# A change to a kernel

A Trainium2 kernel in raw Bass. Each change is traced through the code before it is run; then its result is given, and at the end why.

## The inputs

From the reference program:

~~~python
kernel_name = 'mk_gnn_preln_d4_gnn_r8_e872c0'
~~~

The reference program's inputs, by name, type and shape:

~~~text
x: float32 [12500, 64]
src: int32 [400000]
dst: int32 [400000]
edge_attr_32: float32 [400000, 32]
L0_gnn_W1: float32 [128, 64]
L0_gnn_b1: float32 [64]
L0_gnn_W2: float32 [64, 64]
L0_gnn_b2: float32 [64]
L1_gnn_W1_l: float32 [64, 128]
L1_gnn_b1: float32 [128]
L1_gnn_W1_r: float32 [64, 128]
L1_gnn_W2_l: float32 [128, 64]
L1_gnn_b2: float32 [64]
L1_gnn_W2_r: float32 [128, 64]
L2_gnn_W1: float32 [96, 128]
L2_gnn_b1: float32 [128]
L2_gnn_W2: float32 [128, 64]
L2_gnn_b2: float32 [64]
L2_gnn_W3: float32 [128, 128]
L2_gnn_b3: float32 [128]
L2_gnn_W4: float32 [128, 64]
L2_gnn_b4: float32 [64]
~~~

## The kernel

This version passes the check below. Parts that the changes do not touch are left out, as marked.

~~~python
import numpy as np
import concourse.bass as bass
from concourse import mybir
from contextlib import ExitStack
F32 = mybir.dt.float32
BF16 = mybir.dt.bfloat16
I32 = mybir.dt.int32
I16 = mybir.dt.int16
U8 = mybir.dt.uint8
F16 = mybir.dt.float16
ALU = mybir.AluOpType
ACT = mybir.ActivationFunctionType
AX = mybir.AxisListType.X
PART = 128
NODES, D = 12500, 64
EDGES, DE = 400000, 32
HID = 128
TILES = EDGES // PART
BLOCKS = -(-NODES // PART)
# ... lines 20 to 24 left out
ITERS = -(-(TILES + BLOCKS - 1) // UNROLL)
# ... lines 26 to 29 left out
MAP_CHUNKS = MAPPED // PART
STEP_COLS = MAPPED + UNROLL
CLERKS = 125
GRAINS = 16
PARTS_G = 15
CH = 7
CHUNKS = BLOCKS // CH
CH_N = CH * PART
# ... lines 38 to 42 left out
GROUP = 2
SLOT_G = 8
HALF_G = SLOT_G // 2
GROUP_COLS = 256
HOT = GROUP * BLOCKS
WIN_STEP = GRAINS
WINDOW = PART
WINDOWS = -(-(EDGES // WIN_STEP + 1) // 16) * 16
# ... lines 51 to 56 left out
BATCH = 4
MAP_BATCHES = -(-MAP_CHUNKS // BATCH)
MAP_FIRST = 3 * BATCH
PER_CLERK = CHUNKS * PARTS_G
TILE_WORDS = 2 * PART + 1
HALF_B = BLOCKS // 2
# ... lines 63 to 75 left out
SPAN_BLOCKS = 2 * SRC_G
STRIPS = 7
FIRST_B = (0, 4 * SPAN_BLOCKS)
COUNT_B = (4 * SPAN_BLOCKS, BLOCKS - 4 * SPAN_BLOCKS)
# ... lines 80 to 88 left out
RUN_PAIRS = 14
RUN = RUN_PAIRS * PAIRS_E
WIDE_SLOTS = RUN // SLOT_E
LAST_FIRST = NODES_PAD - PART
WIN_EARLY = 25
# ... lines 94 to 100 stand in the diff
    ctx = ExitStack()
    with ctx:
        def sb(name, shape, dt=F32, stack=ctx):
            return stack.enter_context(nc.sbuf_tensor(name, shape, dt))
        def dram(name, shape, dt=F32):
# ... lines 106 to 108 left out
        OTHER_BRANCH = {"l3_unit": "sum_sum", "l3_sum": "sum_added", "l3_part": "sum_oh", "l3_node": "z_staged",
# ... lines 110 to 113 left out
                        "steps_stored": "ends_turned", "steps_turned": "adj_half0", "map_turned": "adj_half1", "map_done": "adj_half2",
# ... lines 115 to 120 left out
        def S(name):
            name = FINISHED[name][0] if name in FINISHED else OTHER_BRANCH.get(name, name)
            if name not in sems:
                sems[name] = ctx.enter_context(nc.semaphore(name))
            return sems[name]
        def earlier(name):
            return FINISHED[name][1] if name in FINISHED else 0
        adjacency = [dram(f"adjacency{k}", (BLOCKS, PART, COUNT_B[k] * PART), BF16) for k in range(2)]
# ... lines 129 to 141 left out
        h_sb = xh[:, 1, :, :]
# ... lines 143 to 155 left out
        ident = sb("ident", [PART, PART])
# ... lines 157 to 159 left out
        deg_inv = sb("deg_inv", [PART, BLOCKS])
# ... lines 161 to 185 left out
        def split(width, n):
            words = n * 3 * width // 2
            return big[:, ACC_WORDS:ACC_WORDS + words].bitcast(BF16).rearrange("p (g k f) -> p g k f", k=3, f=width)
        squares = big[:, 0:BLOCKS * D].rearrange("p (g f) -> p g f", f=D)
        rows0 = rows[:, :, :, :].rearrange("p s k f -> p (s k f)").rearrange("p (n k f) -> p n k f", n=DEPTH, f=D)
        ps = ctx.enter_context(nc.psum_tensor("ps", [PART, 8, 512], F32))
# ... lines 192 to 213 left out
        def prep_bufs(a):
# ... lines 215 to 218 left out
            return dict(ones=a("ones", [PART, PART]), upto=a("upto", [PART, PART]), twice=a("twice", [PART, PART]), odd=a("odd", [PART, 3, PART]),
                        first=a("first", [CLERKS, PER_CLERK], I32), high_i=a("high_i", [CLERKS, PER_CLERK], I32),
# ... lines 221 to 257 left out
        rows_w = rows[:, :, :, :].rearrange("p s k f -> p (s k f)")
        PAIR = dict(cat=rows_w[:, 0:2 * PART].rearrange("p (b f) -> p b f", b=2), catT=rows_w[:, 2 * PART:4 * PART],
                    h1T=rows_w[:, 4 * PART:6 * PART], sums=rows_w[:, 6 * PART:7 * PART].rearrange("p (b f) -> p b f", b=2),
                    spare=rows_w[:, 8 * PART:8 * PART + 2 * CH * D].rearrange("p (b g f) -> p b g f", b=2, f=D), z=squares)
        TURN = dict(hc=rows_w[:, 0:PART].rearrange("p (b f) -> p b f", b=2), hT=rows_w[0:D + 1, PART:3 * PART],
                    rst=rows_w[:, 3 * PART:5 * PART].rearrange("p (b f) -> p b f", b=2),
                    sums=rows_w[:, 5 * PART:6 * PART].rearrange("p (b f) -> p b f", b=2),
# ... lines 265 to 268 left out
        TAIL = dict(over=chunk_w(0), squares=chunk_w(1), spare=chunk_w(2), carry=small[:, 0, 0:D],
                    norm=rows_w[:, 3 * CH * D:3 * CH * D + 8 * CH].rearrange("p (b k g) -> p b k g", b=2, k=4))
        def l2_pre_bufs(a):
            return dict(hc=a("hc2", [PART, CH, D]), hT=a("hT2", [D + 1, CH_N]), rst=a("rst", [PART, CH, HID]))
        def l2_loop_bufs(a):
            return dict(oh=a("oh2", [PART, SLOTS, SLOT, PART]), ea=a("ea", [DE, SLOTS, SLOT, PART]),
                        act=a("act2", [PART, SLOTS, SLOT, HID]))
        def l2_part_bufs(a):
            return dict(part=a("l3_part", [PART, 2, 2, D]), norm=a("node_norm", [PART, 4, 2]), spare=a("node_spare", [PART, 2, D]))
        node_w = lambda at, words: big[:, (BLOCKS + 1) * HID + at:(BLOCKS + 1) * HID + at + words]
        strip_words = 2 * SRC_G * PART // 2
        NODE = dict(strip=node_w(0, 2 * strip_words).bitcast(BF16).rearrange("p (b o h j) -> p b o h j", b=2, o=2, j=PART),
# ... lines 281 to 285 left out
                    pieces=big[:, 0:(BLOCKS + 1) * HID].bitcast(BF16).rearrange("p (g w) -> p g w", w=2 * HID)[:, :, 0:3 * D])
        def l2_post_bufs(a):
            return dict(m=a("m2", [PART, 2, CH, HID]), hi=a("hi", [PART, 2, CH, D + 1]), mT=a("mT", [PART, CH_N]),
                        hT=a("hTi", [D + 1, CH_N]), gT=a("gT", [PART, CH_N]), squares=chunk_w(0),
                        spare=a("pieces_spare", [PART, CH, D]), norm=a("norm", [PART, 2, 4, CH]))
        with ExitStack() as l0_stack:
            kept = lambda name, shape, dt=F32: sb(name, shape, dt, l0_stack)
            GRP = code_bufs(kept)
            MP, L0 = stage(lambda a: (prep_bufs(a), l0_bufs(a)))
# ... lines 295 to 300 stand in the diff
            l3_sums = kept("l3_sums", [PART, BLOCKS, D])
            tail_strips = stage(lambda a: a("tail_strips", [PART, STRIPS - 2, 2, SRC_G, PART], BF16))
            L2E, L2N = l2_loop_bufs(kept), l2_part_bufs(kept)
        L2N["sums"] = l3_sums
# ... lines 305 to 307 left out
        L3 = dict(sums=rows[:, 0, 0, :].rearrange("p (b f) -> p b f", b=2))
        def bad_groups(eng):
            eng.wait_ge(S("bad_known"), 1)
            _, (bad,) = nc.values_load_multi_w_load_instructions(bad_row[0:1, 0:1], engines=[eng.engine], min_val=0,
                                                                 max_val=GROUPS + PART * (EVEN + HALF_B))
# ... lines 313 to 315 left out
        DENSE = {"l1a": 0, "l1b": 1, "l3": 2}
        def node_at(node, c, j):
            if j >= LAG:
                node(c - 1, j - LAG)
            elif j < NODE_STAGES - LAG:
# ... lines 321 to 372 left out
        def _(sp):
            sp.dma_start(MP["first"][:, :], A["grains"]).then_inc(S("grains_loaded"), 16)
# ... lines 375 to 411 left out
            with sp.Fori(0, CHUNKS // 2) as i:
                for b in range(2):
                    sp.wait_ge(S("q_staged"), i * 2 + b + 1)
                    chunk = bass.ds(i * (2 * CH_N) + b * CH_N, CH_N)
# ... lines 416 to 445 left out
            def store_part(b, part):
                if part == 0:
                    sp.wait_ge(S("l0_evac"), b * 16 + 16)
                half, count = part // 2, COUNT_B[part // 2] // 2
                first = part % 2 * count
# ... lines 451 to 504 left out
                         .to_broadcast([PART, D])).then_inc(S("carry_loaded"), 16)
            sp.dma_start(x_sb[:, 0:BLOCKS - 1, :],
                         A["x"][0:(BLOCKS - 1) * PART, :].rearrange(blocked, p=PART)).then_inc(S("x_loaded"), 16)
            sp.wait_ge(S("x_zeroed"), 2)
# ... lines 509 to 533 stand in the diff
                    skip_runtime_bounds_check_because="tile_row is clamped to TILES - 1 when it is made")
                if not isinstance(i, int) or i:
                    sp.wait_ge(S("l2_pre"), i * SLOTS + (s + 1 - SLOTS))
                for k in range(SLOT):
                    sp.dma_start(L2E["ea"][:, s, k, :], A["edge_attr_T"][bass.ds(tiles[k], 1), :, :]
                                 .rearrange("o f e -> (o f) e")).then_inc(S(f"l2_ea{s}"), 16)
            with sp.If(bad == 0):
                sp.dma_start(masks[:, 0, :].bitcast(I32), A["slot_first"].unsqueeze(0).to_broadcast([PART, EVEN_COLS // SLOT])
                             ).then_inc(S("ends_spread"), 16)
                adjacency_blocks("l1a")
                adjacency_blocks("l1b")
# ... lines 545 to 559 left out
                def strip(g, i, j, part, first):
                    n, half = j - 2, int(first * SPAN_BLOCKS >= FIRST_B[1])
                    if 0 <= n < UNITS:
                        w, group, v = unit_of(g, i, n, part)
                        sp.wait_ge(S("l3_unit"), w + 1)
                        load_strip(NODE["strip"][:, n % 2, :, :, :], half, group, v).then_inc(S(f"l3_strip{n % 2}"), 16)
# ... lines 566 to 584 left out
            with sp.Else():
# ... lines 586 to 593 left out
                sp.dma_start(h1_table.rearrange(blocked, p=PART), h_sb[:, :, :]).then_inc(S("sum_table"), 16)
# ... lines 595 to 612 left out
                sp.dma_start(h3_table.rearrange(blocked, p=PART), h_sb[:, :, :]).then_inc(S("sum_table"), 16)
                finish(sp)
        @block.gpsimd
        def _(pool):
# ... lines 617 to 641 left out
            def gathers(layer, table, width, turn=0):
                ready = turn * (ITERS + 1) * SLOTS
                with pool.Fori(0, ITERS) as i:
                    for s in range(SLOTS):
                        pool.wait_ge(S(f"{layer}_idx"), i * SLOTS + (ready + s + 1))
                        pool.sem_inc(S("pool_begun"), 1)
                        for k in range(SLOT):
                            nc.gpsimd.indirect_dma_start(
                                out=rows[:, s, k, 0:width], out_offset=None, in_=table,
                                in_offset=bass.IndirectOffsetOnAxis(idx[:, s, k:k + 1], 0)).then_inc(S(f"{layer}_rows{s}"), 16)
# ... lines 652 to 708 left out
            with pool.If(bad == 0):
                pool.wait_ge(S("adj_used"), 2 * 2 * BLOCKS)
# ... lines 711 to 731 left out
        def _(act):
            def indices(layer, i, s):
                nc.scalar.copy(idx[:, s, :], src_st[:, bass.ds(i * UNROLL + s * SLOT, SLOT)]).then_inc(S(f"{layer}_idx"), 1)
            def standard_deviation(layer):
                act.wait_ge(S("variance"), NORMS.index(layer) + 1)
# ... lines 737 to 769 left out
            def evac0(n, b, s, pair):
                act.wait_ge(S("l0_built"), n * 2 + pair + 1)
                at = s * (SLOT_G * GROUP) + pair * (HALF_G * GROUP)
# ... lines 773 to 845 left out
            def sums(layer):
                used = DENSE[layer] * ITERS * SLOTS
# ... lines 848 to 944 left out
            with act.Else():
# ... lines 946 to 948 left out
                for t in range(MAP_BATCHES):
                    act.wait_ge(S("map_turned"), t + 1)
                    width = min(BATCH, MAP_CHUNKS - t * BATCH) * PART
# ... lines 952 to 1010 left out
        def _(dve):
# ... lines 1012 to 1016 left out
            def broadcast(ap, shape):
                return ap.unsqueeze(len(shape) - 1).to_broadcast(shape)
# ... lines 1019 to 1059 left out
                link(vec.tensor_tensor_scan(MP["before"][:, 1:], MP["ones"][:, 0:BLOCKS], ps[:, 6, 0:BLOCKS], 0.0, ALU.mult, ALU.add))
# ... lines 1061 to 1075 left out
                link(vec.tensor_scalar(GRP["after"][0:HALF_B - 1, :], iota_p[0:HALF_B - 1, :], float(2 * PART), float(2 * PART), ALU.mult, ALU.add))
                vec.tensor_tensor(GRP["after"][0:HALF_B - 1, :], GRP["done"][:, :], GRP["after"][0:HALF_B - 1, :], ALU.is_lt)
# ... lines 1078 to 1107 left out
            def clear(layer, width, turn=0):
                vec.memset(big[:, 0:(BLOCKS + 1) * width], 0.0).then_inc(S(f"{layer}_cleared"), 1)
                dve.wait_ge(S(f"{layer}_cleared"), turn + 1)
# ... lines 1111 to 1120 left out
            def add_up(layer, width, i, s, bank, m):
                got = blocks_of(i, s)
                for k in range(SLOT):
                    target = acc(width)[:, bass.ds(got[k], 1), :].rearrange("p o f -> p (o f)")
                    vec.tensor_tensor(target, target, bank[:, k * width:(k + 1) * width], ALU.add).then_inc(S(f"{layer}_added"), 1)
                    dve.wait_ge(S(f"{layer}_added"), m * SLOT + k + 1)
# ... lines 1127 to 1140 left out
            def p_pieces(c, b):
# ... lines 1142 to 1145 left out
                pieces = [L0["pst"][:, b, :, k, :] for k in range(3)]
# ... lines 1147 to 1153 left out
            def group_rows(t):
                c, count = WIN_BATCHES[t]
                chunks, shape = slice(c, c + count), [PART, count, PART]
# ... lines 1157 to 1259 left out
            def ends_from_windows():
                at, pick = GRP["pick_at"], GRP["pick"]
# ... lines 1262 to 1293 left out
            def join_p(n, s, b):
# ... lines 1295 to 1299 left out
                pieces = L0E["rows_p"][:, s, :, :].rearrange("p (h j) (k f) -> p h j k f", h=2, k=3)
                vec.tensor_tensor(joined, pieces[:, :, :, 0, :], rows0[:, s, :, :].rearrange("p (h j) f -> p h j f", h=2), ALU.add).then_inc(S("l0_pre"), 1)
                dve.wait_ge(S("l0_pre"), n * 2 + 1)
                vec.tensor_tensor(joined, joined, pieces[:, :, :, 1, :], ALU.add).then_inc(S("l0_pre"), 1)
                dve.wait_ge(S("l0_pre"), n * 2 + 2)
                vec.tensor_tensor(joined, joined, pieces[:, :, :, 2, :], ALU.add).then_inc(S("l0_joined"), 1)
# ... lines 1306 to 1313 left out
            with dve.If(bad == 0):
# ... lines 1315 to 1330 left out
                looped = chain[0]
            chain[0] = chain[1]
            with dve.Else():
# ... lines 1334 to 1341 left out
                dve.sem_inc(S("dve_chain"), looped - chain[0])
            chain[0] = looped
            dve.sem_inc(S("dve_begun"), 1)
# ... lines 1345 to 1355 left out
            def centre1(c):
# ... lines 1357 to 1362 left out
                vec.tensor_reduce(norm[1], TAIL["squares"], AX, ALU.add).then_inc(S("l1a_variance"), 1)
# ... lines 1364 to 1369 left out
            def rest1(c):
                g = slice(c * CH, (c + 1) * CH)
                if c:
                    dve.wait_ge(S("piece"), 4 * c)
                dve.wait_ge(S("tail_top"), earlier("tail_top") + c + 1)
                vec.tensor_tensor(TAIL["spare"], h_sb[:, g, :], h_pieces[:, g, 0, 0:D], ALU.subtract).then_inc(S("tail_rest"), 1)
            def last1(c):
                g = slice(c * CH, (c + 1) * CH)
                dve.wait_ge(S("tail_mid"), earlier("tail_mid") + c + 1)
                vec.tensor_tensor(h_pieces[:, g, 2, 0:D], TAIL["spare"], h_pieces[:, g, 1, 0:D], ALU.subtract).then_inc(S("piece"), 4)
            def sums(layer, width):
# ... lines 1381 to 1389 left out
            def pieces_of(width, g, value, spare, count):
                t = split(width, BLOCKS)
                piece = [t[:, g, k, 0:D] for k in range(3)]
                for k, step in enumerate((
# ... lines 1394 to 1396 left out
                        lambda: vec.tensor_tensor(piece[2], spare, piece[1], ALU.subtract))):
                    step().then_inc(S("piece"), 1)
                    dve.wait_ge(S("piece"), count * 4 + k + 1)
            def block_sums(layer, width):
                with dve.Fori(0, HALF_B) as i:
                    for b in range(2):
                        dve.wait_ge(S("adj_used"), i * 4 + (DENSE[layer] * 2 * BLOCKS + 2 * b + 2))
                        vec.tensor_reduce(acc(width)[:, bass.ds(i * 2 + b, 1), :].rearrange("p o f -> p (o f)"),
                                          ps[:, b, 0:3 * width].rearrange("p (k f) -> p f k", k=3), AX, ALU.add
                                          ).then_inc(S("adj_summed"), 1)
                dve.wait_ge(S("adj_summed"), (DENSE[layer] + 1) * BLOCKS)
            h_pieces = split(D, BLOCKS)
# ... lines 1409 to 1418 left out
                rest1(c - 1)
                if c < CHUNKS:
                    centre1(c)
            last1(CHUNKS - 1)
            dve.wait_ge(S("piece"), 4 * CHUNKS)
            link(vec.memset(rows[:, :, :, D:D + 1], 1.0))
# ... lines 1425 to 1437 stand in the diff
                dve.wait_ge(S("l1_zy"), m + 1)
                zy = ps[:, 4, 0:4 * D].rearrange("p (b f) -> p b f", b=2)
                vec.tensor_copy(PAIR["z"][:, bass.ds(m * 2, 2), :], zy[:, :, 0:D])
                vec.tensor_tensor(h_sb[:, bass.ds(m * 2, 2), :], zy[:, :, D:2 * D],
                                  b2_row[:, :].unsqueeze(1).to_broadcast([PART, 2, D]), ALU.add).then_inc(S("l1_y"), 1)
            def update_pair(i):
                pair = bass.ds(i * 2, 2)
                x, norm, cen = x_sb[:, pair, :], [TURN["norm"][:, k, :] for k in range(4)], TURN["cen"]
                for b in range(2):
                    dve.wait_ge(S("adj_used"), i * 4 + (DENSE["l1b"] * 2 * BLOCKS + (4 if isinstance(i, int) and i == 0 else 2 * b + 2)))
                    vec.tensor_reduce(TURN["sums"][:, b, :], ps[:, b, 0:3 * D].rearrange("p (k f) -> p f k", k=3), AX, ALU.add
                                      ).then_inc(S("adj_summed"), 1)
                dve.wait_ge(S("adj_summed"), i * 2 + (DENSE["l1b"] * BLOCKS + 2))
                vec.tensor_tensor(TURN["sums"], TURN["sums"], broadcast(deg_inv[:, pair], [PART, 2, D]), ALU.mult).then_inc(S("l2_pair"), 1)
                vec.tensor_tensor(x, x, h_sb[:, pair, :], ALU.add).then_inc(S("l2_pair"), 1)
                dve.wait_ge(S("l2_pair"), i * 9 + 2)
                vec.tensor_tensor(x, x, TURN["sums"], ALU.add).then_inc(S("l2_pair"), 1)
                dve.wait_ge(S("l2_pair"), i * 9 + 3)
                dve.sem_inc(S("dve_begun"), 1)
                vec.tensor_reduce(norm[0], x, AX, ALU.add).then_inc(S("l2_pair"), 1)
# ... lines 1458 to 1460 left out
                vec.tensor_tensor(cen, x, broadcast(norm[0], [PART, 2, D]), ALU.subtract).then_inc(S("l2_pair"), 1)
# ... lines 1462 to 1464 left out
                vec.tensor_reduce(norm[1], TURN["squares"], AX, ALU.add).then_inc(S("l2_variance"), 1)
                dve.wait_ge(S("l2_deviation"), i + 1)
                dve.sem_inc(S("dve_begun"), 1)
                vec.reciprocal(norm[3], norm[2]).then_inc(S("l2_pair"), 1)
                dve.wait_ge(S("l2_pair"), i * 9 + 8)
                vec.scalar_tensor_tensor(TURN["hc"], cen, 0.0, broadcast(norm[3], [PART, 2, D]), ALU.max, ALU.mult).then_inc(S("l2_h"), 1)
                dve.wait_ge(S("l2_h"), i + 1)
                dve.sem_inc(S("dve_begun"), 1)
                vec.tensor_copy(h_sb[:, pair, :], TURN["hc"]).then_inc(S("l2_pair"), 1)
# ... lines 1474 to 1484 left out
            order = [slice(c * CH, (c + 1) * CH) for c in reversed(range(CHUNKS))]
# ... lines 1486 to 1513 left out
            def list_steps():
# ... lines 1515 to 1552 left out
                dve.wait_ge(S("map_got"), 16 * MAP_CHUNKS)
                targets = MP2["got"][:, :, 1 + PART:]
                link(vec.tensor_tensor(targets.bitcast(F32), targets, MP2["blk"][:, :].unsqueeze(2).to_broadcast([PART, MAP_CHUNKS, PART]),
                                       ALU.subtract))
                dve.sem_inc(S("map_rel"), 1)
                dve.wait_ge(S("map_done"), MAP_BATCHES)
            chain[1] = chain[0]
            with dve.If(bad == 0):
# ... lines 1561 to 1567 stand in the diff
                dve.wait_ge(S("l1_y"), HALF_B)
                z_pieces = split(D, BLOCKS)
                for c in range(CHUNKS + 1):
                    if c < CHUNKS:
                        g = slice(c * CH, (c + 1) * CH)
                        if c >= 2:
                            dve.wait_ge(S("piece"), 4 * (CHUNKS + c - 1))
                        dve.wait_ge(S("z_top"), earlier("z_top") + c + 1)
                        vec.tensor_tensor(PAIR["spare"][:, c % 2, :, :], PAIR["z"][:, g, :], z_pieces[:, g, 0, :], ALU.subtract).then_inc(S("z_rest"), 1)
                    if c:
                        g = slice((c - 1) * CH, c * CH)
                        dve.wait_ge(S("z_mid"), earlier("z_mid") + c)
                        vec.tensor_tensor(z_pieces[:, g, 2, :], PAIR["spare"][:, (c - 1) % 2, :, :], z_pieces[:, g, 1, :], ALU.subtract
                                          ).then_inc(S("piece"), 4)
# ... lines 1582 to 1591 left out
                first, block = masks[:, 0, :], masks[:, 1, :]
                link(vec.tensor_scalar(block.bitcast(I32), first.bitcast(I32), PART.bit_length() - 1, None, ALU.logical_shift_right))
# ... lines 1594 to 1657 left out
                def node(p, j):
                    pair = bass.ds(p * 2, 2)
# ... lines 1660 to 1664 left out
                    if j == 0:
# ... lines 1666 to 1668 left out
                        vec.tensor_copy(NODE["hi"][:, :, D:D + 1], has_edge[:, pair].unsqueeze(2)).then_inc(S("l2_nodes"), 1)
                    if j == 6:
# ... lines 1671 to 1674 left out
                        dve.sem_inc(S("dve_begun"), 1)
                        then(vec.tensor_reduce(norm[0], x, AX, ALU.add), 3)
                    if j == 7:
# ... lines 1678 to 1680 left out
                        vec.tensor_reduce(norm[1], NODE["squares"], AX, ALU.add).then_inc(S("l3_variance"), 1)
# ... lines 1682 to 1685 left out
                    if j == 10:
                        piece = [NODE["pieces"][:, pair, k * D:(k + 1) * D] for k in range(3)]
# ... lines 1688 to 1690 left out
                        vec.tensor_tensor(piece[2], L2N["spare"][:, :, :], piece[1], ALU.subtract).then_inc(S("l3_pair"), 1)
                cycles(dve, slot, node, summed)
                slot(CYCLES + 1, 0)
                def last_unit(t, k):
# ... lines 1695 to 1698 left out
                    pair, done = bass.ds(v * 2, 2), v + 1
                    x = x_sb[:, pair, :]
                    dve.wait_ge(S("l3_sum"), w + 1)
                    vec.tensor_tensor(x, x, L2N["sums"][:, pair, :], ALU.add).then_inc(S("l3_sum"), 1)
# ... lines 1703 to 1714 left out
            with dve.Else():
# ... lines 1716 to 1719 left out
                vec.tensor_scalar(deg_inv[:, :], degrees, 1.0, None, ALU.max).then_inc(S("l1_degree"), 1)
                dve.wait_ge(S("l1_degree"), 1)
                vec.reciprocal(deg_inv[:, :], deg_inv[:, :]).then_inc(S("l1_degree"), 1)
                dve.wait_ge(S("l1_degree"), 2)
                with dve.Fori(0, CHUNKS) as c:
                    vec.tensor_tensor(L1["cat"][:, :, 0:D], sums1[:, bass.ds(c * CH, CH), 0:D],
                                      broadcast(deg_inv[:, bass.ds(c * CH, CH)], [PART, CH, D]), ALU.mult)
                    vec.tensor_copy(L1["cat"][:, :, D:2 * D], h_sb[:, bass.ds(c * CH, CH), :]).then_inc(S("l1_nodes"), 1)
# ... lines 1728 to 1748 left out
                vec.tensor_reduce(small[:, 1, :], squares, AX, ALU.add).then_inc(S("variance"), 1)
                dve.wait_ge(S("deviation"), NORMS.index("l2") + 1)
                dve.sem_inc(S("dve_begun"), 1)
                vec.reciprocal(small[:, 3, :], small[:, 2, :]).then_inc(S("l2_pair"), 1)
                dve.wait_ge(S("l2_pair"), 8)
                normed(h_sb[:, :, :], 0, BLOCKS).then_inc(S("l2_pair"), 1)
                vec.memset(L2R["hT"][D:D + 1, :], 1.0)
                dve.wait_ge(S("l2_pair"), 9)
                with dve.Fori(0, CHUNKS) as c:
                    vec.tensor_copy(L2R["hc"][:, :, :], h_sb[:, bass.ds(c * CH, CH), :]).then_inc(S("l2_h"), 1)
# ... lines 1759 to 1791 left out
        def _(pe):
            mm = nc.tensor.matmul
# ... lines 1794 to 1811 left out
            mm(ps[:, 7, 0:BLOCKS], MP["ones"][:, :], MP["before"][:, 0:BLOCKS], start=False, stop=True).then_inc(S("nodes_counted"), 1)
# ... lines 1813 to 1820 left out
            nc.tensor.transpose(ps[0:D, 0, PART:PART + D + 1], b_agg[:, :], ident[0:D + 1, 0:D + 1]).then_inc(S("folded"), 1)
            pe.wait_ge(S("fold_turned"), earlier("fold_turned") + 1)
            mm(ps[:, 0, 0:HID], MP["foldT"][:, 0:PART], w3_a[:, :], start=True, stop=True)
            mm(ps[0:D + 1, 0, HID:2 * HID], MP["foldT"][:, PART:], w3_a[:, :], start=True, stop=True).then_inc(S("folded"), 1)
# ... lines 1825 to 1858 left out
            mm(ps[0:1, 0, 511:512], GRP["sum"][:, :], ones_col, start=True, stop=True).then_inc(S("bad_total"), 1)
# ... lines 1860 to 1881 left out
            def msg0(m, s):
# ... lines 1883 to 1885 left out
                mm(ps[:, 2, 0:PAIRS_E], w_msg[:, :], L0E["pre"][:, s % 2, :], start=True, stop=True).then_inc(S("l0_msg"), 1)
# ... lines 1887 to 1896 left out
            def build0(n, s, pair):
                pe.wait_ge(S("l0_hot"), n + 1)
                if not isinstance(n, int) or n >= 1:
                    pe.wait_ge(S("l0_evac"), n * 2 - 1 + pair)
                for g in range(pair * HALF_G, (pair + 1) * HALF_G):
                    at = (g % 2) * GROUP_COLS
# ... lines 1903 to 1926 left out
            with pe.If(bad == 0):
# ... lines 1928 to 1941 left out
                mm(ps[:, 3, 384:384 + BLOCKS], GRP["pick"][:, 5, :], GRP["placed"][:, 0:BLOCKS], start=False, stop=True).then_inc(S("ends_turned"), 1)
# ... lines 1943 to 1957 left out
            def sums(layer, width):
                turn = DENSE[layer]
                with pe.Fori(0, ITERS) as i:
                    for s in range(SLOTS):
                        pe.wait_ge(S(f"sum_rows{s}"), i * (16 * SLOT) + 16 * SLOT * (turn * ITERS + 1))
                        pe.wait_ge(S("sum_oh"), i * SLOTS + (turn * (ITERS + 1) * SLOTS + s + 1))
# ... lines 1964 to 1967 left out
            def hidden_turn(m):
                pe.wait_ge(S("l1_nodes"), m + 1)
                if not isinstance(m, int) or m:
                    pe.wait_ge(S("l1_catT"), m)
                for k in range(2):
                    ins = nc.tensor.transpose(turned(PART, 2, k), PAIR["cat"][:, k, :], ident[:, :])
                ins.then_inc(S("l1_cat"), 1)
            def hidden(m):
                pe.wait_ge(S("l1_catT"), m + 1)
                mm(ps[:, 3, 0:2 * PART], w1_cat[:, :], PAIR["catT"], start=True, stop=True).then_inc(S("l1_hid"), 1)
            def hidden_out(m):
# ... lines 1979 to 1981 left out
                for k in range(2):
                    ins = mm(turned(PART, 4, k), PAIR["h1T"][:, k * PART:(k + 1) * PART], w2_cat[:, :], start=True, stop=True)
                ins.then_inc(S("l1_zy"), 1)
            def source_turn(m):
                pe.wait_ge(S("l2_h"), m + 1)
                pe.sem_inc(S("pe_begun"), 1)
                for k in range(2):
                    ins = nc.tensor.transpose(turned(D, 2, k), TURN["hc"][:, k, :], ident[:, :])
                ins.then_inc(S("l2_hT"), 1)
            def source_out(m):
                pe.wait_ge(S("l2_hT_out"), m + 1)
# ... lines 1993 to 2057 stand in the diff
                pe.wait_ge(S(f"l2_ea{s}"), i * (16 * loads) + 16 * loads)
                if not isinstance(n, int) or n >= 2:
                    pe.wait_ge(S("l2_joined"), n - 1)
                for k in range(SLOT):
                    ins = mm(ps[:, s % 2, k * HID:(k + 1) * HID], L2E["ea"][:, s, k, :], w_e[:, :], start=True, stop=True)
                ins.then_inc(S("l2_pre"), 1)
            def sum2(m, s, i):
# ... lines 2065 to 2068 left out
                for k in range(SLOT):
                    ins = mm(ps[:, 4 + s % 2, k * HID:(k + 1) * HID], L2E["oh"][:, s, k, :], L2E["act"][:, s, k, :],
# ... lines 2071 to 2073 left out
            def turn2(n):
# ... lines 2075 to 2077 left out
                for k in range(CH):
                    nc.tensor.transpose(turned(PART, 0, k), L2P["m"][:, n % 2, k, :], ident[:, :])
                for k in range(CH):
                    ins = nc.tensor.transpose(turned(D + 1, 2, k), L2P["hi"][:, n % 2, k, :], ident[:, :])
# ... lines 2082 to 2097 left out
            with pe.If(bad == 0):
                block_sums("l1a", D, (hidden_turn, hidden, hidden_out))
                block_sums("l1b", D, (source_turn, source_out))
                pe.wait_ge(S("r_staged"), HALF_B)
# ... lines 2102 to 2142 left out
                def node(p, j):
# ... lines 2144 to 2151 left out
                    if j == 3:
# ... lines 2153 to 2156 left out
                        mm(ps[:, 7, 0:2 * PART], w3_h[:, :], NODE["hT"], start=False, stop=True).then_inc(S("l2_g"), 1)
# ... lines 2158 to 2168 left out
                for t in range(TAIL_STATIC):
                    if t == BLOCKS // 2 - UNITS:
                        pe.wait_ge(S("l3_pair"), HALF_B)
# ... lines 2172 to 2176 left out
            with pe.Else():
                pe.wait_ge(S("block_cols"), 1)
                mm(ps[:, 0, 0:1], MP2["tri"][:, 0, :], MP2["cols"][:, 4:5], start=True, stop=True).then_inc(S("block_summed"), 1)
                pe.wait_ge(S("block_cols"), 2)
                mm(ps[:, 0, 1:2], MP2["tri"][:, 1, :], MP2["cols"][:, 6:7], start=True, stop=True).then_inc(S("block_summed"), 1)
                pe.wait_ge(S("block_cols"), 3)
                for m in range(MAP_MMS):
# ... lines 2184 to 2187 left out
                    mm(ps[0:1, 2 * (m % 2) + 1, 0:MAP_COLS], ones_col, MP2["begun"][:, of], start=True, stop=True).then_inc(S("steps_summed"), 1)
# ... lines 2189 to 2201 left out
                with pe.Fori(0, CHUNKS) as c:
                    pe.wait_ge(S("l1_nodes"), c + 1)
                    for k in range(CH):
                        ins = nc.tensor.transpose(turned(PART, 0, k), L1["cat"][:, k, :], ident[:, :])
                    ins.then_inc(S("l1_cat"), 1)
# ... lines 2207 to 2252 left out
def kernel(**inputs):
# ... lines 2254 to 2276 left out
    begin = np.arange(WINDOWS)[:, None] * WIN_STEP + np.arange(WINDOW)[None, :]
# ... lines 2278 to 2284 left out
~~~

## The check

Each version is built for the chip and then run in the instruction-level simulator with its race detector on. The run must end, and the outputs must be finite and agree with the reference within bounds. A version can fail by a data race, a semaphore race, a deadlock, NaN or inf, wrong values, a read of memory that it has not written, or a refusal by the build. The simulator fills memory that was never written with NaN and refuses most reads of bytes that still belong to an earlier tile.

## Change 1, to the kernel above

~~~diff
--- before.py
+++ after.py
@@ -94,7 +94,9 @@
 WIN_BATCHES = [(c, min(BATCH, WIN_EARLY - c)) for c in range(0, WIN_EARLY, BATCH)] + [(c, BATCH) for c in range(WIN_EARLY, REAL_CHUNKS, BATCH)]
 GROUP_BATCHES = len(WIN_BATCHES)
 WIN_MARKS = (16, WIN_EARLY, WIN_EARLY + 16, REAL_CHUNKS)
-AHEAD_AT = (9, 11)
+LED = 4
+LED_BLOCKS = 2 * LED
+ORDER = dict(l1a=(1, 3, 0, 2), l1b=(0, 1, 2, 3))
 MAP_COLS = 416
 MAP_MMS = MAPPED // MAP_COLS
 def gnn_kernel(nc, A, out):
@@ -295,6 +297,7 @@
             ADJ = adj_bufs(kept)
             L0E = stage(l0_loop_bufs)
         SUM, L1, L2R, RING, MP2 = (stage(m) for m in (sum_bufs, l1_bufs, l2_pre_bufs, ring_bufs, map_bufs))
+        LEADS = RING["adj"][:, :, 0:LED_BLOCKS * CH, :].rearrange("p b (o h) j -> p b o h j", h=CH)
         L2P = stage(l2_post_bufs)
         with ExitStack() as l2_stack:
             kept = lambda name, shape, dt=F32: sb(name, shape, dt, l2_stack)
@@ -509,25 +512,44 @@
             sp.dma_start(x_sb[0:LAST_ROWS, BLOCKS - 1, :], A["x"][(BLOCKS - 1) * PART:, :]).then_inc(S("x_loaded"), 16)
             def adjacency_blocks(layer):
                 used = DENSE[layer] * 2 * BLOCKS
-                def half(b, k, first, after=None):
-                    if after is not None:
-                        sp.wait_ge(S("adj_used"), used + after)
-                    elif not first:
-                        sp.wait_ge(S("adj_used"), b * 2 + (used + k - 3))
+                def half(i, n, waits=True):
+                    k = ORDER[layer][n]
+                    if waits:
+                        sp.wait_ge(S("adj_used"), i * 4 + (used + n - 3))
                     sp.dma_start(RING["adj"][:, k // 2, FIRST_B[k % 2]:FIRST_B[k % 2] + COUNT_B[k % 2], :].rearrange("p h j -> p (h j)"),
-                                 adjacency[k % 2][bass.ds(b + k // 2, 1), :, :].rearrange("o p f -> (o p) f")
+                                 adjacency[k % 2][bass.ds(i * 2 + k // 2, 1), :, :].rearrange("o p f -> (o p) f")
                                  ).then_inc(S(f"adj_half{k}"), 16)
-                for k in range(4):
-                    half(0, k, layer != "l1b")
-                order = [(1, 0), (1, 2), (2, 0), (2, 2), (1, 1), (1, 3), (2, 1), (2, 3)] if layer == "l1a" else [(1, 0), (1, 2), (1, 1), (1, 3)]
-                for n, (i, k) in enumerate(order):
-                    half(i * 2, k, False, n + 1)
-                    if layer == "l1b" and n == 1:
+                if layer == "l1a":
+                    for c in range(CHUNKS):
+                        if c >= 2:
+                            sp.wait_ge(S("adj_used"), c - 1)
+                        k = int(c * CH >= FIRST_B[1])
+                        at = c * CH - FIRST_B[k]
+                        sp.dma_start(LEADS[:, c % 2, :, :, :].rearrange("p o h j -> p o (h j)"),
+                                     adjacency[k][0:LED_BLOCKS, :, at * PART:(at + CH) * PART].rearrange("o p f -> p o f")
+                                     ).then_inc(S(f"adj_half{c % 2 * 2}"), 16)
+                        if c == 1:
+                            for n in range(2):
+                                half(LED, n, False)
+                    sp.wait_ge(S("adj_used"), CHUNKS - 1)
+                    half(LED, 2, False)
+                    sp.wait_ge(S("adj_used"), 4 * LED)
+                    half(LED, 3, False)
+                    with sp.Fori(LED + 1, HALF_B) as i:
+                        for n in range(4):
+                            half(i, n)
+                    return
+                for n, k in enumerate(ORDER["l1a"]):
+                    sp.wait_ge(S("adj_used"), used + n - 3)
+                    half(0, k, False)
+                for n in range(4):
+                    half(1, n)
+                    if n == 1:
                         sp.wait_ge(S("piece"), 4 * 2 * CHUNKS)
                         sp.dma_start(edges, A["edges_T"].rearrange("k p t -> p k t")).then_inc(S("ends_spread"), 16)
-                with sp.Fori(1 + len(order) // 4, HALF_B) as i:
-                    for k in range(4):
-                        half(i * 2, k, False)
+                with sp.Fori(2, HALF_B) as i:
+                    for n in range(4):
+                        half(i, n)
             def attributes(i, s):
                 _, tiles = nc.values_load_multi_w_load_instructions(
                     tile_row[0:1, bass.ds(i * UNROLL + s * SLOT, SLOT)], engines=[sp.engine], min_val=0, max_val=TILES - 1,
@@ -1425,13 +1447,22 @@
             dve.sem_inc(S("sum_nodes"), 1)
             def node_pair(i):
                 pair = bass.ds(i * 2, 2)
-                if not isinstance(i, int):
+                led = isinstance(i, int) and i < LED
+                if not isinstance(i, int) or i:
                     dve.wait_ge(S("l1_nodes"), i)
                 for b in range(2):
-                    dve.wait_ge(S("adj_used"), i * 4 + (6 - 2 * i if isinstance(i, int) and i < 2 else 2 * b + 2))
-                    vec.tensor_reduce(PAIR["sums"][:, b, :], ps[:, 5 + b if isinstance(i, int) and i == 1 else b, 0:3 * D].rearrange("p (k f) -> p f k", k=3), AX, ALU.add
+                    if led:
+                        dve.wait_ge(S("adj_used"), min(CHUNKS + i, 4 * LED))
+                        sums = ps[:, 4 + i, b * 3 * D:(b + 1) * 3 * D]
+                    else:
+                        dve.wait_ge(S("adj_used"), i * 4 + (3 + b))
+                        sums = ps[:, b, 0:3 * D]
+                    vec.tensor_reduce(PAIR["sums"][:, b, :], sums.rearrange("p (k f) -> p f k", k=3), AX, ALU.add
                                       ).then_inc(S("adj_summed"), 1)
                 dve.wait_ge(S("adj_summed"), i * 2 + 2)
+                if not isinstance(i, int) or i:
+                    dve.wait_ge(S("l1_cat"), i)
+                    dve.sem_inc(S("dve_begun"), 1)
                 vec.tensor_tensor(PAIR["cat"][:, :, 0:D], PAIR["sums"], broadcast(deg_inv[:, pair], [PART, 2, D]), ALU.mult)
                 vec.tensor_copy(PAIR["cat"][:, :, D:2 * D], h_sb[:, pair, :]).then_inc(S("l1_nodes"), 1)
             def z_pair(m):
@@ -1561,7 +1592,10 @@
                 node_pair(0)
                 node_pair(1)
                 z_pair(0)
-                with dve.Fori(2, HALF_B) as i:
+                for i in range(2, LED):
+                    node_pair(i)
+                    z_pair(i - 1)
+                with dve.Fori(LED, HALF_B) as i:
                     node_pair(i)
                     z_pair(i - 1)
                 z_pair(HALF_B - 1)
@@ -1993,65 +2027,117 @@
                 for k in range(2):
                     ins = mm(turned(PART, 3, k), TURN["hT"][:, k * PART:(k + 1) * PART], w_r[:, :], start=True, stop=True)
                 ins.then_inc(S("l2_r"), 1)
-            def block_sums(layer, width, between=()):
-                t = split(width, BLOCKS)
-                def half(i, k, first):
-                    pe.wait_ge(S(f"adj_half{k}"), i * 16 + (DENSE[layer] * HALF_B * 16 + 16))
-                    if k % 2 == 0 and not first:
+            def block_sums(layer, width, between):
+                pieces = split(width, BLOCKS)
+                zero_row = ident[0:1, 1:2].broadcast_to([1, 6 * width])
+                source_pieces = lambda source: pieces[:, source, :, :].rearrange("p k f -> p (k f)")
+                loaded = lambda k: (DENSE[layer] * (HALF_B - LED) - (LED if layer == "l1a" else 0) + (CHUNKS // 2 if k % 2 == 0 else 0)) * 16 + 16
+                begin, end = FIRST_B[ORDER[layer][0] % 2], (FIRST_B[ORDER[layer][0] % 2] - 1) % BLOCKS
+                def half(i, n):
+                    k = ORDER[layer][n]
+                    pe.wait_ge(S(f"adj_half{k}"), i * 16 + loaded(k))
+                    if begin == FIRST_B[k % 2]:
                         pe.wait_ge(S("adj_summed"), i * 2 + (DENSE[layer] * BLOCKS + k // 2 - 1))
+                    half_mms(k)
+                def half_mms(k):
                     for h in range(COUNT_B[k % 2]):
                         source = FIRST_B[k % 2] + h
-                        ins = mm(ps[:, k // 2, 0:3 * width], RING["adj"][:, k // 2, source, :],
-                                 t[:, source, :, :].rearrange("p k f -> p (k f)"),
-                                 start=source == 0, stop=source == BLOCKS - 1)
+                        ins = mm(ps[:, k // 2, 0:3 * width], RING["adj"][:, k // 2, source, :], source_pieces(source),
+                                 start=source == begin, stop=source == end)
                     ins.then_inc(S("adj_used"), 1)
-                def ahead(i, k):
-                    pe.wait_ge(S(f"adj_half{k}"), i * 16 + (DENSE[layer] * HALF_B * 16 + 16))
-                    for h in range(COUNT_B[k % 2]):
-                        source = FIRST_B[k % 2] + h
-                        ins = mm(ps[:, 5 + k // 2, 0:3 * width], RING["adj"][:, k // 2, source, :],
-                                 t[:, source, :, :].rearrange("p k f -> p (k f)"),
-                                 start=source == 0, stop=source == BLOCKS - 1)
-                    ins.then_inc(S("adj_used"), 1)
-                def chunks():
+                def led_chunk(c):
+                    pe.wait_ge(S(f"adj_half{c % 2 * 2}"), c // 2 * 16 + 16)
+                    pe.wait_ge(S("piece"), 4 * (1 + c))
+                    if c == 0:
+                        for i in range(LED):
+                            mm(ps[:, 4 + i, 0:6 * width], ident[0:1, :], zero_row, start=True, stop=False)
+                    for i in range(LED):
+                        for b in range(2):
+                            for h in range(CH):
+                                source = c * CH + h
+                                ins = mm(ps[:, 4 + i, b * 3 * width:(b + 1) * 3 * width], LEADS[:, c % 2, 2 * i + b, h, :], source_pieces(source),
+                                         start=False, stop=b == 1 and source == BLOCKS - 1)
+                        if c == CHUNKS - 1 and i != LED - 2:
+                            ins.then_inc(S("adj_used"), 1)
+                    if c < CHUNKS - 1:
+                        ins.then_inc(S("adj_used"), 1)
+                    for b in range(2):
+                        if c * CH == FIRST_B[1]:
+                            pe.wait_ge(S(f"adj_half{2 * b + 1}"), LED * 16 + loaded(1))
+                        for source in range(max(c * CH, FIRST_B[1]), (c + 1) * CH):
+                            ins = mm(ps[:, b, 0:3 * width], RING["adj"][:, b, source, :], source_pieces(source),
+                                     start=source == begin, stop=False)
+                        if c == CHUNKS - 1:
+                            ins.then_inc(S("adj_used"), 1)
+                def chunk(c):
+                    for k in range(4):
+                        if c * CH == FIRST_B[k % 2]:
+                            pe.wait_ge(S(f"adj_half{k}"), loaded(k))
+                    pe.wait_ge(S("piece"), 4 * (DENSE[layer] * CHUNKS + 1 + c))
+                    for b in range(2):
+                        for source in range(c * CH, (c + 1) * CH):
+                            ins = mm(ps[:, b, 0:3 * width], RING["adj"][:, b, source, :], source_pieces(source),
+                                     start=source == 0, stop=source == BLOCKS - 1)
+                        if (c + 1) * CH in (FIRST_B[1], BLOCKS):
+                            ins.then_inc(S("adj_used"), 1)
+                if layer == "l1a":
+                    turn, hid, out = between
                     for c in range(CHUNKS):
-                        for k in range(4):
-                            if c * CH == FIRST_B[k % 2]:
-                                pe.wait_ge(S(f"adj_half{k}"), DENSE[layer] * HALF_B * 16 + 16)
-                        pe.wait_ge(S("piece"), 4 * (DENSE[layer] * CHUNKS + 1 + c))
-                        for b in range(2):
-                            for source in range(c * CH, (c + 1) * CH):
-                                ins = mm(ps[:, b, 0:3 * width], RING["adj"][:, b, source, :],
-                                         t[:, source, :, :].rearrange("p k f -> p (k f)"),
-                                         start=source == 0, stop=source == BLOCKS - 1)
-                            if (c + 1) * CH in (FIRST_B[1], BLOCKS):
-                                ins.then_inc(S("adj_used"), 1)
-                        if layer == "l1a" and c in AHEAD_AT:
-                            ahead(1, 2 * AHEAD_AT.index(c))
-                if layer == "l3":
-                    for k in range(4):
-                        half(0, k, True)
+                        led_chunk(c)
+                    pe.wait_ge(S("adj_half0"), LED * 16 + loaded(0))
+                    half_mms(0)
+                    turn(0)
+                    pe.wait_ge(S("adj_half2"), LED * 16 + loaded(2))
+                    half_mms(2)
+                    hid(0)
+                    half(5, 0)
+                    out(0)
+                    turn(1)
+                    half(5, 1)
+                    hid(1)
+                    half(5, 2)
+                    out(1)
+                    turn(2)
+                    half(5, 3)
+                    hid(2)
+                    half(6, 0)
+                    out(2)
+                    turn(3)
+                    half(6, 1)
+                    hid(3)
+                    half(6, 2)
+                    out(3)
+                    turn(4)
+                    half(6, 3)
+                    hid(4)
+                    half(7, 0)
+                    out(4)
+                    turn(5)
+                    half(7, 1)
+                    hid(5)
+                    half(7, 2)
+                    out(5)
+                    turn(6)
+                    half(7, 3)
+                    hid(6)
+                    half(8, 0)
+                    out(6)
+                    half(8, 1)
+                    turn(7)
+                    half(8, 2)
+                    hid(7)
+                    half(8, 3)
+                    out(7)
+                    looped = 9
                 else:
-                    chunks()
-                if layer == "l1a" and between:
-                    ahead(1, 1)
-                    between[0](0)
-                    ahead(1, 3)
-                    between[1](0)
-                    for k in range(4):
-                        half(2, k, True)
-                        if k == 0:
-                            between[2](0)
-                        else:
-                            between[k - 1](1)
-                    looped = 3
-                else:
+                    for c in range(CHUNKS):
+                        chunk(c)
                     looped = 1
                 with pe.Fori(looped, HALF_B) as i:
-                    for k in range(4):
-                        half(i, k, False)
-                        if 0 < k <= len(between):
-                            between[k - 1](i - 1)
+                    for n in range(4):
+                        half(i, n)
+                        if 0 < n <= len(between):
+                            between[n - 1](i - 1)
                 for work in between:
                     work(HALF_B - 1)
             def pre2(n, s, i, loads=SLOT):
~~~

### Trace

1. The diff, in order.
 - Constants: `AHEAD_AT` goes; `LED = 4`, `LED_BLOCKS = 8` and `ORDER` (l1a `(1, 3, 0, 2)`, l1b `(0, 1, 2, 3)`) come.
 - `LEADS`: a view of `RING["adj"]`, sources 0 to 55 of both slots.
 - SP `adjacency_blocks`: new load order and new waits on `adj_used`, with increments of `adj_half0..3`.
 - DVE `node_pair`: led sums read banks 4 to 7, the others banks 0 and 1; a new wait on `l1_cat` and a new `dve_begun` increment.
 - DVE loop: pairs 2 and 3 are unrolled.
 - PE `block_sums`: `led_chunk`, `chunk`, `half`, `half_mms`, zero-row matmuls into banks 4 to 7, and a hand-written sequence up to pair 8.

2. Constants. `BLOCKS` = 98, `CH` = 7, `CHUNKS` = 14, `HALF_B` = 49. With `FIRST_B[1] = 4 * SPAN_BLOCKS` the span is 14 if seven spans cover 98 blocks, so `FIRST_B` = (0, 56) and `COUNT_B` = (56, 42). Half k sits in slot k//2: k=0 is slot 0 sources 0..55, k=1 slot 0 sources 56..97, k=2 slot 1 sources 0..55, k=3 slot 1 sources 56..97.

3. `LEADS` shape. 56 sources split as (o=8, h=7), so a slot is [128, 8, 7, 128]. The DRAM side, `adjacency[k][0:8, :, at*128:(at+7)*128]`, is [128, 8, 896] after the rearrange, as is the destination. For c=13, `at` = 91 - 56 = 35 and the end is 42, which is inside. The old code loaded pairs 1 and 2 with no store wait inside this function, so the stores are not gated here. Shapes agree.

4. l1a count of `adj_used` on PE. `led_chunk` 0..12 adds one each, 13. Chunk 13 adds one after i=0, i=1 and i=3, giving 14, 15, 16, then one for each b, giving 17 and 18. `half_mms(0)` gives 19 and `half_mms(2)` 20. Pairs 5..48 add 4 each: 20 + 176 = 196 = 2 * BLOCKS, the same total as before.

5. Does SP overwrite a lead slot early in l1a? Chunk c waits for `c - 1`: c=2 waits for 1, after chunk 0; c=13 waits for 12, after chunk 11. `half(LED, 2)` is k=0 and waits for 13, after chunk 12, the last user of slot 0. `half(LED, 3)` is k=2 and waits for 16, after i=3 of chunk 13. The loop at i=5 waits for 17, 18, 19 and 20 for k=1, 3, 0, 2, and those are exactly the increments of the same regions. These l1a waits match their readers.

6. `loaded(k)`. In l1a with even k: (-4 + 7)*16 + 16 = 64, so at i=4 the wait is 128, the eighth load (seven chunks plus one). Odd k: -48, so at i=4 it is 16, the first. In l1b even k: (45 + 7)*16 + 16 = 53 loads, after 52 in l1a; odd k: 46, after 45. The values agree.

7. Zero row and PSUM. `ident[0:1, 1:2]` is 0 and the output is 384 fp32 columns, inside one bank. It clears and sets the bits over all four quadrants, so later `start=False` matmuls add onto zero in both 192-column parts. By the Trainium skill's PSUM page, this is how one `first_mm` can serve two groups in a bank. Banks 0 and 1 start at source 56 and stop at 55 in l1a; no other start falls between. Earlier readers of banks 4 to 7 are in omitted lines.

8. DVE reads. Led pairs wait for 14, 15, 16, 16. Pair 0 reads bank 4 while PE goes on to bank 5; pair 2 waits until i=3 is done. A non-led pair waits for `i * 4 + (3 + b)`: i=4 gives 19 and 20, the completed banks 0 and 1; i=48 gives 195 and 196. PE restarts bank 0 at i=5 after `adj_summed` >= 9, which is the b=0 reduce of pair 4. `out(0)` writes bank 4 only after `l1_nodes` >= 1, hence after pair 0's reduce. `PAIR["cat"]` is rewritten after `l1_cat` >= i, so after the transposes that read it.

9. l1b, first loads. SP runs `for n, k in enumerate(ORDER["l1a"])` with waits 193, 194, 195, 196 for k=1, 3, 0, 2. Pair 48 of l1a frees k=1, 3, 0, 2 in that order. `half(0, k, False)` passes k as n, and `ORDER["l1b"][k]` = k. These four are sound.

10. l1b, pair 1. SP runs `for n in range(4): half(1, n)` with `sp.wait_ge(S("adj_used"), i * 4 + (used + n - 3))`, used = 196. The waits are n=0 (k=0): 197; n=1 (k=1): 198; n=2 (k=2): 199; n=3 (k=3): 200. Does PE free the halves of pair 0 in the order 0, 1, 2, 3? Pair 0 runs through `chunk(c)`, which increments for each b when `(c + 1) * CH in (FIRST_B[1], BLOCKS)`. At c=7 (56): b=0 gives 197 and b=1 gives 198. At c=13 (98): b=0 gives 199 and b=1 gives 200. The order is therefore k=0, 2, 1, 3.

11. Consequence. Value 198 says that sources 0..55 of slot 1 were used. It says nothing of slot 0 sources 56..97. SP then starts the DMA of block 2 into `RING["adj"][:, 0, 56:98, :]`, which PE reads as block 0 in chunks 8..13, all after 198. Does another wait hold SP? The one on `piece` stands after `half(1, n)` for n == 1, so it comes too late. The removed list `[(1, 0), (1, 2), (1, 1), (1, 3)]` with `n + 1` had k=1 wait for the third increment; that protection has gone.

12. Is something on the PE side holding it? PE waits on `adj_half1` at chunk 8 for load 46, which the earlier DMA meets; nothing delays the new DMA until chunk 13. The new DMA and the matmuls on slot 0 sources 56..97 are unordered.

13. Later trips of l1b: from i=2, `half` on PE runs in order 0, 1, 2, 3, so `i * 4 + (196 + n - 3)` matches; i=48 is the same. Only pair 1 is off.

14. Weighing. l1a counts hold. The k=1 load for pair 1 of l1b is released one increment too soon on every schedule, and PE is about to read that very region. The write and the reads overlap with nothing ordering them. A data race is forecast, and wrong values would follow if it were not caught.

Verdict before the run: it fails with a data race (chance of passing: 4 in 100).

### Result

The version deadlocked.

~~~text
DeadlockException: Deadlock detected!
simulate(): machine quiescent with 45 timeline(s) still parked — deadlock:
  core 0 I-11121: parked on SemWait { wait: SyncWait { sync_type: semaphore, id: 236, ant_name: Some("l1_zy"), wait_mode: sem_ge_imm, wait_value: Some(1), wait_reg: None }, receive_overhead_ns: 7 }
  core 0 I-25263: parked on SemWait { wait: SyncWait { sync_type: semaphore, id: 242, ant_name: Some("adj_summed"), wait_mode: sem_ge_imm, wait_value: Some(9), wait_reg: None }, receive_overhead_ns: 29 }
~~~

## Trying a fix

DVE is parked in `z_pair(0)` at `l1_zy` >= 1. PE is parked in `half(5, 0)`: k=1, so `adj_summed` >= 5*2 + (0 + 0 - 1) = 9, the first reduce of pair 4. The new PE list puts `out(0)`, which raises `l1_zy`, after that half; DVE reaches pair 4 only after `z_pair(2)`. Thus `half(5, 0)` must follow `out(2)`, and the same slip puts `half(6, 0)` before `out(3)` and `half(7, 0)` before `out(4)`. Reordering PE suffices; moving DVE's reduces would need more `PAIR["sums"]` and `PAIR["cat"]` buffers. Separately, steps 10 to 12 hold: l1b's pair 1 loads k=1 at 198 although 199 frees it, so loads must follow 0, 2, 1, 3.

~~~diff
--- before.py
+++ after.py
@@ -543,6 +543,7 @@
                     sp.wait_ge(S("adj_used"), used + n - 3)
                     half(0, k, False)
-                for n in range(4):
-                    half(1, n)
+                for n, k in enumerate((0, 2, 1, 3)):
+                    sp.wait_ge(S("adj_used"), used + n + 1)
+                    half(1, k, False)
                     if n == 1:
                         sp.wait_ge(S("piece"), 4 * 2 * CHUNKS)
@@ -2091,26 +2092,26 @@
                     half_mms(2)
                     hid(0)
-                    half(5, 0)
                     out(0)
                     turn(1)
-                    half(5, 1)
                     hid(1)
-                    half(5, 2)
                     out(1)
                     turn(2)
+                    hid(2)
+                    out(2)
+                    half(5, 0)
+                    turn(3)
+                    half(5, 1)
+                    hid(3)
+                    half(5, 2)
+                    out(3)
                     half(5, 3)
-                    hid(2)
+                    turn(4)
                     half(6, 0)
-                    out(2)
-                    turn(3)
                     half(6, 1)
-                    hid(3)
+                    hid(4)
                     half(6, 2)
-                    out(3)
-                    turn(4)
+                    out(4)
                     half(6, 3)
-                    hid(4)
                     half(7, 0)
-                    out(4)
                     turn(5)
                     half(7, 1)
~~~

Before each first half of pairs 5 to 8, PE now has issued the `out` that lets DVE reach the awaited reduce, and `turn`, `hid`, `out` keep their order. `turn(5)` still follows `half(5, 3)`. Counts are unchanged. In l1b the waits 197 to 200 now match k=0, 2, 1, 3. What remains is likely risk from left-out lines: earlier users of banks 4 to 7, ACT's evacuations, or a count of `dve_begun`. Chance of passing: 77 in 100.

The patched version passed the check.

The run confirms the new PE order and the corrected l1b waits together; neither hunk was run alone, and the patched version was not run on a chip. The patch cures both faults. It gives up running pair 5's and 6's early halves between the first pairs' hidden stages. Another place is DVE: earlier reduces with separate sums. "would need more `PAIR["sums"]` and `PAIR["cat"]` buffers" is false: reduces write only sums. "must follow 0, 2, 1, 3" is too: k=1 could wait for 199 in the old order. The forecast's remaining risks guessed at left-out lines.

## Why change 1 failed

The rule comes from the code: an increment cannot arrive if it stands behind, in its own engine's stream, a wait that needs the other engine's blocked increment. Before the change, `half(2, 0, True)` skipped the `adj_summed` wait, and `between[2](0)` could be reached.

The second fault's rule: a load into a region that PE reads may start only after an increment that follows PE's last read of it. In l1b the removed order list gave k=1 the third increment.

The waits are real semaphore waits in program order, so a chip would hang too. The Trainium skill's page on debugging hangs lists an unsatisfiable set of semaphore waits as a usual cause.

The trace in hindsight. Step 8 went wrong. It wrote "PE restarts bank 0 at i=5 after `adj_summed` >= 9, which is the b=0 reduce of pair 4" and used this only as protection for bank 0. It assumed DVE could reach that reduce and never set `z_pair(0)` beside PE's order `half(5, 0)` then `out(0)`. Both orders are printed. In the old kernel bank 0 was covered at that place by `turn(0)`'s wait on `l1_nodes`.

Step 14's "l1a counts hold" is true of `adj_used` but says nothing of progress. It also ranked the l1b fault first, though l1b comes after the point where l1a stops.

The race of steps 10 to 12 recounts correctly, but no run reached it unmended. The patched version does not have it, since k=1 now waits for `used + n + 1` = 199.

To carry over. When a change lets one engine run several pairs ahead, write both engines' waits and increments side by side in program order and check that each wait's value is produced before the producer blocks on something still behind that wait; the value awaited by a wait that protects a bank must also be reachable.
